# A change to a kernel

A Trainium2 kernel in raw Bass. Each change is traced through the code before it is run; then its result is given, and at the end why.

## The inputs

The reference program's inputs, by name, type and shape:

~~~text
x: float32 [32, 64, 512]
ctx_1024: float32 [32, 64, 128]
mask_SxS2_ff0: float32 [64, 64]
L0_attn_Wq_d: float32 [512, 12]
L0_attn_bq_d: float32 [12]
L0_attn_W_qk: float32 [12, 128]
L0_attn_b_qk: float32 [128]
L0_attn_Wkv_d: float32 [512, 4]
L0_attn_bkv_d: float32 [4]
L0_attn_Wv_u: float32 [4, 512]
L0_attn_bv_u: float32 [512]
L0_attn_Wo: float32 [512, 512]
L0_attn_bo: float32 [512]
L0_ffn_W_up: float32 [512, 512]
L0_ffn_gate_w: float32 [4, 512]
L0_ffn_expert_bias: float32 [4]
L0_ffn_lora_A: float32 [4, 8, 512]
L0_ffn_lora_B: float32 [4, 512, 8]
L1_attn_up_w: float32 [128, 512]
L1_attn_gate_w: float32 [128, 512]
L1_attn_local_point: float32 [128]
L1_attn_local_approx_output: float32 [512, 128]
L1_attn_fuse_weight: float32 [512, 128, 6]
L1_attn_discount_factor: float32 [6]
L1_attn_ffn_gate_w: float32 [1248, 512]
L1_attn_ffn_up_w: float32 [1248, 512]
L1_attn_ffn_down_w: float32 [512, 1248]
L1_xattn_Wq: float32 [64, 64]
L1_xattn_Wk: float32 [64, 64]
L1_xattn_Wv: float32 [64, 64]
L1_xattn_Wskip: float32 [64, 64]
L1_ffn_gate_w: float32 [512, 8]
L1_ffn_up_w: float32 [512, 1024]
L1_ffn_down_w: float32 [1024, 512]
L1_ffn_fc1_w: float32 [512, 256]
L1_ffn_fc2_w: float32 [256, 512]
L1_ffn_expert_w: float32 [256, 256]
L1_ffn_ln_gamma: float32 [512]
L1_ffn_ln_beta: float32 [512]
~~~

## The kernel

This version passes the check below. Parts that the changes do not touch are left out, as marked.

~~~python
import math
from contextlib import ExitStack
import concourse.bass as bass
from concourse import mybir
F32 = mybir.dt.float32
F16 = mybir.dt.float16
BF16 = mybir.dt.bfloat16
ALU = mybir.AluOpType
ACT = mybir.ActivationFunctionType
AX = mybir.AxisListType
NSEQ, S, D = 32, 64, 512
TOK = NSEQ * S
NT = TOK // 128
# ... lines 14 to 16 left out
CH = 128 * TC
# ... lines 18 to 95 left out
def high(act, nc, c, i, t_ready, hi_ready, xt, ps):
# ... lines 97 to 99 left out
def low(v, nc, c, i, hi_ready, xt_ready, xt, ps):
# ... lines 101 to 110 left out
def update_tile(v, nc, held, c, i, ready, x_sum, scale, read, marks, credit=1):
# ... lines 112 to 142 left out
def transpose_unit(nc, pe, held, sems, p_t, prob, u, slot):
    exp_ready, pt_ready, t_ready = sems
    pe.wait_ge(exp_ready, u + 1)
    for b in range(2):
        pe.wait_ge(pt_ready, 2 * u + b + 1)
# ... lines 148 to 159 left out
def low_pt(nc, v, pt_high, pt_ready, pt, p_t, u, slot):
    for b in range(2):
        v.wait_ge(pt_high, 2 * u + b + 1)
        nc.vector.scalar_tensor_tensor(pt[1][:, slot, b, :], p_t[:, b, :], PS, pt[0][:, slot, b, :],
                                       ALU.mult, ALU.subtract).then_inc(pt_ready, 1)
def stage_a(nc, held, a):
    with ExitStack() as es:
# ... lines 167 to 175 left out
        N = NC * 2 * TC
# ... lines 177 to 217 left out
        vb_clear, xn_ready, tr_ready, xt_ready, lat_ready, kf_ready, kh_ready, keys_ready, bd_ready, vt_ready, \
            vb_high, vb_ready, q_ready, q_high, q_low, s_ready, top_ready, m_ready, mx_ready, st_ready, exp_ready, \
            pt_high, pt_ready, v_ready, rec_ready, z_ready, zt_ready, zt_high, zt_low, o_ready, x_read, bn_ready, \
            stats, wc_high, wc_split, x_stats, bd_clear, bd_in, kq_clear, id_ready, pat, cast, wkq_ready, wqk_ready, wv_ready, \
            fold_ready, wvo_read, y_high, y_low, growth_ready, growth_exp, delta_ready, par_v, masks_ready, next_clear, kt_in, cd_in, next_high, next_ks, next_low, next_vb, par_a, par_b, par_c = (sem(n) for n in (
                "vb_clear", "xn_ready", "tr_ready", "xt_ready", "lat_ready", "kf_ready", "kh_ready", "keys_ready",
                "bd_ready", "vt_ready", "vb_high", "vb_ready", "q_ready", "q_high", "q_low", "s_ready", "top_ready",
                "m_ready", "mx_ready", "st_ready", "exp_ready", "pt_high", "pt_ready", "v_ready", "rec_ready",
                "z_ready", "zt_ready", "zt_high", "zt_low", "o_ready", "x_read", "bn_ready", "stats", "wc_high", "wc_split", "x_stats", "bd_clear", "bd_in",
# ... lines 227 to 238 left out
        after = {N: [("P", NC - 1, 1), ("Y", NC - 1, 2)], N + 1: [("P", NC - 1, 2)]}
# ... lines 240 to 252 left out
        held.rs_steps = 4 * NC - 2
# ... lines 254 to 256 left out
        with nc.Block() as block:
# ... lines 258 to 305 left out
            def _(pool):
# ... lines 307 to 326 left out
                def low_p(n):
                    pool.wait_ge(pt_high, n + 1)
                    nc.gpsimd.tensor_tensor(pt[1][:, n % 3, :, :], ex[:, n % 2, :, :], pt[0][:, n % 3, :, :],
                                            ALU.subtract).then_inc(pt_ready, 1)
                put(nc.gpsimd.memset(held.ident[:], 1.0))
                put(nc.gpsimd.memset(held.mhalf[:], -0.5))
                pool.wait_ge(pat, built)
                band(held.ident[:], 0, [[-1, 128]], 1)
                for t in (held.ones[:], sel_a, sel_wv):
                    put(nc.gpsimd.memset(t, 1.0))
                pool.wait_ge(pat, built)
                band(sel_a, 0, [[-DL, 8], [-32, 3]], DL)
                for g in range(2):
                    band(sel_wv[:, :, 16 * g:16 * g + 16].rearrange("p o (s e) -> p o s e", e=8), -8 * DH * g,
                         [[128, 4], [-16 * DH, 2], [-DH, 8]], DH)
                assert built == 13
                for w in vb:
                    nc.gpsimd.memset(w[:], 0.0).then_inc(vb_clear, 1)
                pool.wait_ge(vb_clear, 2)
                for h in range(2):
                    nc.gpsimd.memset(vb[0][64 * h:64 * h + 64, :, :, h, DL:DL + 1], AS).then_inc(vb_clear, 1)
                pool.wait_ge(vb_clear, 4)
                rstd(0)
                put(nc.gpsimd.memset(held.units[:], -AS))
                put(nc.gpsimd.memset(sel_b, 1.0))
                pool.wait_ge(pat, built)
                band(sel_b, 0, [[-DH, 2], [-32, 4]], DH)
                assert built == 17
                rstd(1)
                def rstd_next(c):
                    tiles = slice(TC * c, TC * c + TC)
                    pool.wait_ge(stats, TC * (c + 1))
                    nc.gpsimd.tensor_scalar(held.ve[:, tiles], held.mv[:, tiles, 1], EPS, None,
                                            ALU.add).then_inc(held.rs_ready, 1)
                    pool.wait_ge(held.rs_ready, 2 * NC + 2 * c + 1)
                    nc.gpsimd.tensor_tensor(held.rstd[:, tiles, 0], held.ve[:, tiles], held.mhalf[:, tiles],
                                            ALU.pow).then_inc(held.rs_ready, 1)
                halves = [(slice(64 * h, 64 * h + 64), h) for h in range(2)]
                bn, vn, cn = held.b_bd, held.b_vb, held.b_cd[:, 0, :, :]
                def next_step(m):
                    if m < 2:
# ... lines 368 to 374 stand in the diff
                    elif m in (3, 5):
                        h = (m - 3) // 2
                        pool.wait_ge(kt_in, 256)
                        if h:
                            pool.wait_ge(next_low, h)
                        nc.gpsimd.tensor_scalar(held.b_ks, held.b_kt[:, 0, :, :].rearrange("p k n -> p (k n)"),
                                                held.mask_bs[:, h:h + 1], None, ALU.mult).then_inc(next_ks, 1)
                    elif m in (4, 6):
                        h = (m - 4) // 2
                        pool.wait_ge(next_ks, h + 1)
                        pool.wait_ge(next_high, h + 1)
                        nc.gpsimd.tensor_tensor(bn[1][:, h, :, 0:128], held.b_ks.rearrange("p (k n) -> p k n", k=KB),
                                                bn[0][:, h, :, 0:128], ALU.subtract).then_inc(next_low, 1)
                    elif m == 7:
                        pool.wait_ge(cd_in, 64)
                        nc.gpsimd.tensor_scalar(cn, cn, AS, None, ALU.mult).then_inc(next_vb, 1)
                    elif m == 8:
                        pool.wait_ge(next_vb, 1)
                        pool.wait_ge(pt_ready, N - 2)
                        for r, h in halves:
                            nc.gpsimd.tensor_copy(vn[0][r, 0:2, :, h, 0:DH],
                                                  cn[r].rearrange("p b (g d) -> p b g d", g=G8)).then_inc(next_vb, 1)
                        pool.wait_ge(next_vb, 3)
                    else:
                        pool.wait_ge(pt_ready, N - 1)
                        for r, h in halves:
                            pool.wait_ge(next_vb, 2 + h)
                            nc.gpsimd.tensor_tensor(vn[1][r, 0:2, :, h, 0:DH],
                                                    cn[r].rearrange("p b (g d) -> p b g d", g=G8),
                                                    vn[0][r, 0:2, :, h, 0:DH], ALU.subtract).then_inc(next_vb, 1)
                        pool.wait_ge(next_vb, 5)
# ... lines 406 to 413 stand in the diff
                        rstd(2 + n // 4)
                    if n in (N - 6, N - 3):
                        rstd_next(0 if n == N - 6 else 1)
                rstd_next(2)
                pool.wait_ge(held.rs_ready, 4 * NC - 2)
            @block.vector
            def _(v):
                made = 0
                def step(ins):
                    nonlocal made
                    made += 1
                    ins.then_inc(cast, 1)
                def stats_x(c):
                    v.wait_ge(x_in[c], 16)
                    for i in range(TC):
                        nc.vector.bn_stats(xst[:, i, :], held.X[:, TC * c + i, :]).then_inc(x_stats, 1)
                    v.wait_ge(x_stats, 2 * TC * c + TC)
                    for i in range(TC):
                        nc.vector.bn_aggr(held.mv[:, TC * c + i, :], xst[:, i, :]).then_inc(x_stats, 1)
                    v.wait_ge(x_stats, 2 * TC * c + 2 * TC)
                def norm(c, i):
                    v.wait_ge(held.rs_ready, 2 * c + 2)
                    if TC * c + i >= 2:
                        v.wait_ge(tr_ready, TC * c + i - 1)
                    norm_tile(nc, held, xn[:, i % 2, :], TC * c + i).then_inc(xn_ready, 1)
                def make_keys(c):
                    v.wait_ge(kf_ready, c + 1)
                    if c:
                        v.wait_ge(q_ready, 4 * c)
                    if c >= 2:
                        v.wait_ge(bd_in, 192 * (c - 1))
                    nc.vector.tensor_copy(kh[0:KQ, :], kf[0:KQ, :]).then_inc(kh_ready, 1)
                    v.wait_ge(kh_ready, c + 1)
                    nc.vector.scalar_tensor_tensor(keys[0:KQ, :], kh[0:KQ, :], held.sel_low[0:KQ, 0:1], kf[0:KQ, :],
                                                   ALU.mult, ALU.subtract).then_inc(keys_ready, 1)
                def spread(c, heads):
                    v.wait_ge(keys_ready, c + 1)
                    v.wait_ge(bd_clear, 1 + c % 2)
                    if c >= 2:
                        v.wait_ge(st_ready, 2 * TC * (c - 1))
                    for h in heads:
# ... lines 455 to 481 left out
                def norm_z(t):
# ... lines 483 to 489 left out
                    nc.vector.tensor_tensor(z[:, i, :, :, :], sums[:, :, :, 0:DL],
                                            rec[:].rearrange("p s (h a) -> p s h a", a=1)
                                            .broadcast_to([128, 2, UH, DL]), ALU.mult).then_inc(z_ready, 1)
# ... lines 493 to 598 left out
                def before_peak(c, j):
                    more, tail = c + 1 < NC, c > 0
                    if j == 0 and more:
                        norm(c + 1, 2)
                        norm(c + 1, 3)
# ... lines 604 to 617 left out
                def after_peak(c, j):
# ... lines 619 to 630 left out
                    if j == (6 if c == 0 else 1) and c + 2 < NC:
                        norm(c + 2, 0)
                        norm(c + 2, 1)
# ... lines 634 to 660 left out
                for i in range(TC):
                    norm(0, i)
# ... lines 663 to 676 left out
                norm(1, 0)
                norm(1, 1)
# ... lines 679 to 700 left out
            def _(act):
# ... lines 702 to 722 left out
                def high_z(c):
                    act.wait_ge(zt_ready, c + 1)
                    if c:
                        act.wait_ge(o_ready, TC * c)
                    nc.scalar.activation(zt[0][:], bank(("Z", c, 0)), ACT.Copy, scale=AS).then_inc(zt_high, 1)
# ... lines 728 to 732 left out
                def front(use):
# ... lines 734 to 742 left out
                    if kind == "Z":
                        high_z(c)
# ... lines 745 to 753 left out
                def expo(n):
                    act.wait_ge(st_ready, n + 1)
                    if n >= 2:
                        act.wait_ge(pt_ready, n - 1)
# ... lines 758 to 764 left out
                def delta(b):
                    nc.scalar.activation(
                        bd[96:104, b, :, :, :],
                        held.ident[96:104, 96:104].rearrange("p (a h b) -> p a h b", a=1, b=1).broadcast_to([8, 8, 8, S]),
                        ACT.Copy, scale=SH).then_inc(delta_ready, 1)
# ... lines 770 to 786 left out
                delta(0)
                delta(1)
# ... lines 789 to 816 left out
            def _(pe):
# ... lines 818 to 865 left out
                def turn_z(c):
                    pe.wait_ge(z_ready, TC * c + TC)
                    for i in range(TC):
                        for s in range(2):
                            for g in range(2):
                                r = slice(64 * g, 64 * g + 64)
                                at = 128 * i + 64 * s
                                last = nc.tensor.matmul(bank(("Z", c, 0))[r, at:at + 64],
                                                        z[r, i, s, :, :].rearrange("p h d -> p (h d)"),
                                                        held.ident[r, r], start=True, stop=True)
                    last.then_inc(zt_ready, 1)
# ... lines 877 to 890 left out
                def turn_y(i):
                    pe.wait_ge(z_ready, TC * (NC - 1) + i + 1)
# ... lines 893 to 912 left out
                def front(use):
# ... lines 914 to 927 left out
                    if kind == "Z":
                        turn_z(c)
# ... lines 930 to 977 left out
                def attend(n):
                    c, i, slot = n // 8, n % 8 // 2, n % 2
                    pe.wait_ge(pt_ready, n + 1)
                    pe.wait_ge(vb_ready, 2 * c + 2)
                    if slot == 0 and n:
                        pe.wait_ge(z_ready, n // 2)
# ... lines 984 to 1016 left out
                        for use in chunk_uses(n // 8, n % 8):
                            front(use)
                        keep_warm(light(n // 8, n % 8))
                    else:
                        for use in after[n]:
                            front(use)
                    if n + 1 < N:
                        turn_top(n + 1)
                    if n % 8 == 1 and n // 8 + 1 < NC and n < N:
                        latents(n // 8 + 1, range(2, KB))
                for use in final:
                    front(use)
def part_b(nc, held, a, es):
    p = Part()
    if True:
        def sb(name, shape, dt=F32):
            return es.enter_context(nc.sbuf_tensor("b_" + name, shape, dt))
        def sem(name):
            return held.sems.enter_context(nc.semaphore("b_" + name))
        VC = 2 * (DH + 1)
        N = NC * NU
        xn, xt = held.d_xn, held.d_xt
        kt, bd, ks, cd, vb = held.b_kt, held.b_bd, held.b_ks, held.b_cd, held.b_vb
        top = sb("top", [128, 2, UH], BF16)
        prob = held.wf_hi[:, 0:8 * D].bitcast(F32).rearrange("p (b h k) -> p b h k", b=2, h=UH)
        pt = [w[:, 8 * D:12 * D].rearrange("p (b q n) -> p b q n", b=2, q=2) for w in (held.wf_hi, held.wf_lo)]
        rec = sb("rec", [128, 2, UH])
        o = held.wf_lo[:, 0:4 * D].bitcast(F32).rearrange("p (b k q h d) -> p b k q h d", b=2, k=KB, q=4, h=2)
        p_s, p_t, p_x, p_v = held.p_up, held.p_y[:, 0:2, :], held.p_y[:, 2, :], held.p_y[:, 3, :]
        vb_ready, xn_ready, tr_ready, hi_ready, xt_ready, bd_high, bd_ready, ks_ready, \
            s_ready, top_ready, sub_ready, exp_ready, t_ready, pt_high, pt_ready, v_ready, rec_ready, \
            z_ready, x_ready, bn_ready, stats, nm_ready = (sem(n) for n in (
                "vb_ready", "xn_ready", "tr_ready", "hi_ready",
                "xt_ready", "bd_high", "bd_ready", "ks_ready", "s_ready", "top_ready", "sub_ready", "exp_ready", "t_ready",
                "pt_high", "pt_ready", "v_ready", "rec_ready", "z_ready", "x_ready", "bn_ready", "stats", "nm_ready"))
        kt_in = [sem(f"kt_in_{b}") for b in range(2)]
        cd_in = [sem(f"cd_in_{b}") for b in range(2)]
        VB = 5
        VW = 8
        ctx_b = a["ctx"].rearrange("(b k) n -> k b n", k=S)
        rs_at = held.rs_steps = held.rs_steps + 2
# ... lines 1058 to 1063 stand in the diff
                    t, b = TC * c + i, i % 2
                    sp.wait_ge(bd_high, 2 * t - 2)
                    sp.wait_ge(ks_ready, 2 * t - 2)
                    for k in range(KB):
                        for g in range(2):
                            at = DH * (2 * k + g)
                            sp.dma_start(kt[64 * g:64 * g + 64, b, k, :],
                                         a["ctx_t"][at:at + DH, 128 * t:128 * t + 128]
                                         .rearrange("(a d) n -> a d n", a=1).broadcast_to([4, DH, 128])
                                         ).then_inc(kt_in[b], 16)
                    sp.wait_ge(vb_ready, VB * t + VB)
                    for h in range(2):
                        sp.dma_start(cd[64 * h:64 * h + 64, b, :, :],
                                     ctx_b[:, 2 * t:2 * t + 2, :]).then_inc(cd_in[b], 16)
                for i in range(2, TC):
                    fetch(0, i)
                for c in range(1, NC):
                    for i in range(TC):
                        fetch(c, i)
            def gpsimd(pool):
                late = slice(NT - TC, NT)
                nc.gpsimd.tensor_scalar(held.ve[:, late], held.mv[:, late, 1], EPS, None, ALU.add).then_inc(held.rs_ready, 1)
                pool.wait_ge(held.rs_ready, rs_at - 1)
                nc.gpsimd.tensor_tensor(held.rstd[:, late, 0], held.ve[:, late], held.mhalf[:, late],
                                        ALU.pow).then_inc(held.rs_ready, 1)
                pool.wait_ge(held.rs_ready, rs_at)
                nc.gpsimd.tensor_tensor(held.nmr[:], held.mv[:, :, 0], held.rstd[:, :, 0], ALU.mult).then_inc(nm_ready, 1)
                pool.wait_ge(nm_ready, 1)
                nc.gpsimd.tensor_scalar(held.nmr[:], held.nmr[:], -1.0, None, ALU.mult).then_inc(nm_ready, 1)
                pool.sem_inc(vb_ready, 3 * VB)
                pool.sem_inc(bd_ready, 5)
                def tile(c, i, fresh):
                    t, b = TC * c + i, i % 2
                    for h in range(2):
                        wait_apart(pool, vb_ready if h == 0 else bd_ready, VB * t + 2 * VB if h == 0 else 2 * t + 4,
                                   held.apart)
                        wait_apart(pool, ks_ready, 2 * t + h + 1, held.apart)
                        wait_apart(pool, bd_high, 2 * t + h + 1, held.apart)
                        nc.gpsimd.tensor_tensor(bd[1][:, h, :, 128 * i:128 * i + 128],
                                                ks.rearrange("p (k n) -> p k n", k=KB),
                                                bd[0][:, h, :, 128 * i:128 * i + 128],
# ... lines 1105 to 1142 left out
            def vector(v):
                def norm(t):
# ... lines 1145 to 1154 left out
                        v.wait_ge(sub_ready, n - 1)
                    nc.vector.tensor_reduce(top[:, slot, :],
                                            p_s[:, 2 * slot:2 * slot + 2, :].rearrange("p b (h k) -> p (b h) k", k=S),
                                            AX.X, ALU.max, negate=True).then_inc(top_ready, 1)
                def low_p(n):
                    low_pt(nc, v, pt_high, pt_ready, pt, p_t, n, n % 2)
                def norm_o(n):
                    slot, t = n % 2, n // 2
                    sums = p_v[:, 0:2 * KB * VC].rearrange("p (k q n) -> p k q n", k=KB, n=DH + 1)
                    v.wait_ge(v_ready, VW + n + 1)
                    nc.vector.reciprocal(rec[:, slot, :].rearrange("p (k q) -> p k q", k=KB),
                                         sums[:, :, :, DH]).then_inc(rec_ready, 1)
                    v.wait_ge(rec_ready, n + 1)
                    nc.vector.tensor_tensor(
                        o[:, t % 2, :, 2 * slot:2 * slot + 2, :, :].rearrange("p k q h d -> p k (q h) d"),
                        sums[:, :, :, 0:DH],
                        rec[:, slot, :].rearrange("p (k q a) -> p k q a", k=KB, a=1).broadcast_to([128, KB, 4, DH]),
                        ALU.mult).then_inc(z_ready, 1)
                def add(t):
                    v.wait_ge(z_ready, 2 * t + 2)
                    nc.vector.tensor_tensor(held.X[:, t, :], held.X[:, t, :],
                                            o[:, t % 2, :, :, :, :].rearrange("p k q h d -> p (k q h d)"),
                                            ALU.add).then_inc(x_ready, 1)
                def measure(t):
                    v.wait_ge(x_ready, t + 1)
                    nc.vector.bn_stats(held.st[:, t % TC, :], held.X[:, t, :]).then_inc(bn_ready, 1)
                    v.wait_ge(bn_ready, t + 1)
                    nc.vector.bn_aggr(held.mv[:, t, :], held.st[:, t % TC, :]).then_inc(stats, 1)
                norm(0)
                norm(1)
                low_x(0)
                low_x(1)
                for n in range(-2, N + 2):
                    if n >= N - 2:
                        norm_o(n - 2)
                    if 0 <= n < N:
                        low_p(n)
                    if 2 <= n < N - 2:
                        norm_o(n - 2)
                    if n >= 2 and n % 2:
                        add(n // 2 - 1)
# ... lines 1196 to 1201 stand in the diff
                        low_x(n // 2 + 2)
                    if n >= 4 and n % 2 == 0:
                        measure(n // 2 - 2)
                measure(NT - 1)
            def scalar(act):
                def norm(t):
                    act.wait_ge(nm_ready, 2)
                    act.wait_ge(tr_ready, t - 1)
                    nc.scalar.activation(xn[:, t % 2, :], held.X[:, t, :], ACT.Identity, bias=held.nmr[:, t:t + 1],
                                         scale=held.rstd[:, t, 0:1]).then_inc(xn_ready, 1)
                def high_x(t):
                    tile = slice(128 * (t % TC), 128 * (t % TC) + 128)
                    act.wait_ge(tr_ready, t + 1)
                    if t >= TC:
                        act.wait_ge(s_ready, 2 * (t - TC) + 2)
                    nc.scalar.activation(xt[0][:, :, tile], p_x.rearrange("p (k n) -> p k n", k=KB),
                                         ACT.Copy, scale=XS).then_inc(hi_ready, 1)
                def high_keys(t):
                    tile = slice(128 * (t % TC), 128 * (t % TC) + 128)
                    if t >= 2:
                        act.wait_ge(kt_in[t % 2], 128 * (t // 2))
                    if t >= TC:
                        act.wait_ge(s_ready, 2 * (t - TC) + 2)
                    for h in range(2):
                        nc.scalar.activation(bd[0][:, h, :, tile], kt[:, t % 2, :, :], ACT.Copy,
                                             scale=held.mask_bs[:, h:h + 1]).then_inc(bd_high, 1)
                def keys(t, h):
                    act.wait_ge(bd_ready, 2 * t + 3 + h)
                    nc.scalar.activation(ks, kt[:, t % 2, :, :].rearrange("p k n -> p (k n)"), ACT.Copy,
                                         scale=held.mask_bs[:, h:h + 1]).then_inc(ks_ready, 1)
                def expo(n):
                    slot = n % 2
                    act.wait_ge(sub_ready, n + 1)
                    if n >= 2:
                        act.wait_ge(t_ready, 2 * n - 2)
                    nc.scalar.activation(prob[:, slot, :, :],
                                         p_s[:, 2 * slot:2 * slot + 2, :].rearrange("p b (h k) -> p (b h) k", k=S),
                                         ACT.Exp, scale=DH ** -0.5 / (XS * AS)).then_inc(exp_ready, 1)
                def high_p(n):
                    if n >= 2:
                        act.wait_ge(v_ready, VW + n - 1)
# ... lines 1243 to 1252 left out
                for n in range(-2, N):
                    if n in (N - 6, N - 4):
                        p.c.norm(act, (n - N + 6) // 2)
# ... lines 1256 to 1259 left out
                    if n == N - 2:
                        p.c.high(act, 0)
                        p.c.high(act, 1)
                    if n % 2 == 0 and n // 2 + 3 < NT:
                        norm(n // 2 + 3)
# ... lines 1265 to 1273 left out
            def tensor(pe):
# ... lines 1275 to 1314 left out
                def turn_p(n):
                    pe.wait_ge(exp_ready, n + 1)
                    for q in range(2):
                        if n:
                            pe.wait_ge(pt_ready, 2 * n + q - 1)
# ... lines 1320 to 1324 left out
                def attend(n):
                    slot, t = n % 2, n // 2
                    pe.wait_ge(pt_ready, 2 * n + 2)
                    pe.wait_ge(vb_ready, VB * t + 3 * VB)
                    if n:
                        pe.wait_ge(z_ready, n)
# ... lines 1331 to 1341 left out
                for n in range(-2, N + 1):
# ... lines 1343 to 1350 left out
                    if n == N - 2:
                        p.c.trans(pe, 0)
                        p.c.trans(pe, 1)
                    if n == N - 1:
                        p.c.aux(pe, 0)
                        p.c.main(pe, 0)
# ... lines 1357 to 1360 left out
def part_c(nc, held, a, es):
    def sb(name, shape, dt=F32):
        return es.enter_context(nc.sbuf_tensor("c_" + name, shape, dt))
    def sem(name):
        return held.sems.enter_context(nc.semaphore("c_" + name))
# ... lines 1366 to 1386 left out
    held.rs_d = held.rs_steps - 2 * NC
# ... lines 1388 to 1396 left out
        for c in range(NC):
            for q, t in enumerate(EARLY):
                if TC * c <= t - 2 < TC * c + TC:
                    weights(q)
            rstd_chunk(nc, pool, held, c, stats, held.rs_d + 2 * c)
    def low(v, t):
        v.wait_ge(hi_ready, t + 1)
        nc.vector.scalar_tensor_tensor(
            xt[1][:, t % 2, :, :].rearrange("p k n -> p (k n)"), p_t(t), XS,
            xt[0][:, t % 2, :, :].rearrange("p k n -> p (k n)"), ALU.mult, ALU.subtract).then_inc(xt_ready, 1)
    def gate(v, t):
        k = 4 * t
        v.wait_ge(aux_ready, t + 1)
        nc.vector.scalar_tensor_tensor(logit[:], p_aux(t)[:, 0:EX4], 1.0 / (XS * WS), held.ebias[:],
                                       ALU.mult, ALU.add).then_inc(gated, 1)
        v.wait_ge(gated, k + 1)
        nc.vector.tensor_reduce(top[:, 0:1], logit[:], AX.X, ALU.max).then_inc(gated, 1)
        v.wait_ge(gated, k + 2)
        nc.vector.scalar_tensor_tensor(pick[:], logit[:], top[:, 0:1], held.rank[:],
                                       ALU.is_equal, ALU.mult).then_inc(gated, 1)
        v.wait_ge(gated, k + 3)
        nc.vector.tensor_reduce(top[:, 1:2], pick[:], AX.X, ALU.max).then_inc(gated, 1)
        v.wait_ge(gated, k + 4)
        nc.vector.scalar_tensor_tensor(
            z32[:], pick[:].rearrange("p (e b) -> p e b", b=1).broadcast_to([128, EX4, R8]), top[:, 1:2],
            p_aux(t)[:, EX4:CG].rearrange("p (e r) -> p e r", e=EX4), ALU.is_equal, ALU.mult).then_inc(zp_ready, 1)
    def low_z(v, t):
        v.wait_ge(zh_ready, t + 1)
        nc.vector.scalar_tensor_tensor(zcat[:, t % 2, 2 * RZ:3 * RZ], z32[:].rearrange("p e r -> p (e r)"),
                                       ZS / (XS * WS), zcat[:, t % 2, 0:RZ], ALU.mult, ALU.subtract).then_inc(zl_ready, 1)
    def update(v, t):
        v.wait_ge(out_ready, t + 1)
        nc.vector.scalar_tensor_tensor(held.X[:, t, :], p_out(t), 1.0 / (XS * WS), held.X[:, t, :],
                                       ALU.mult, ALU.add).then_inc(updated, 1)
    def measure(v, t):
        stats_tile(v, nc, held, t // TC, t % TC, updated, t + 1, (held.apart, stats))
    def vector(v, norm_next, low_next):
        rows = slice(RZ, 2 * RZ)
        v.wait_ge(lora_hi, 1)
        nc.vector.scalar_tensor_tensor(held.lora[rows, :], held.lora_raw[rows, :], BS, held.lora[rows, :],
                                       ALU.mult, ALU.subtract).then_inc(lora_lo, 1)
# ... lines 1438 to 1444 stand in the diff
            if t == NT - 2:
                norm_next(0)
                norm_next(1)
            if t:
                measure(v, t - 1)
        low_next(0)
        norm_next(2)
        low_next(1)
        norm_next(3)
        update(v, NT - 1)
        low_next(2)
        low_next(3)
        measure(v, NT - 1)
    def norm(act, t):
        act.wait_ge(held.nmr_ready, 2 * (t // TC) + 2)
        if t >= 2:
            act.wait_ge(t_ready, t - 1)
        nc.scalar.activation(xn[:, t % 2, :], held.X[:, t, :], ACT.Identity, bias=held.nmr[:, t:t + 1],
                             scale=held.rstd[:, t, 0:1]).then_inc(xn_ready, 1)
    def high(act, t):
        act.wait_ge(t_ready, t + 1)
        if t >= 2:
            act.wait_ge(out_ready, t - 1)
        nc.scalar.activation(xt[0][:, t % 2, :, :].rearrange("p k n -> p (k n)"), p_t(t), ACT.Copy,
                             scale=XS).then_inc(hi_ready, 1)
    def high_z(act, t):
        act.wait_ge(zp_ready, t + 1)
        if t >= 2:
            act.wait_ge(zt_ready, t - 1)
        nc.scalar.activation(zcat[:, t % 2, 0:2 * RZ].rearrange("p (a n) -> p a n", a=2),
                             z32[:].rearrange("p e r -> p (e r)").rearrange("p (a n) -> p a n", a=1)
                             .broadcast_to([128, 2, RZ]), ACT.Copy, scale=ZS / (XS * WS)).then_inc(zh_ready, 1)
    def copy_z(act, t):
        act.wait_ge(zt_ready, t + 1)
        if t >= 2:
            act.wait_ge(out_ready, t - 1)
        nc.scalar.activation(zt[:, t % 2, :], p_zt[0:3 * RZ, :], ACT.Copy).then_inc(zc_ready, 1)
    def scalar(act, weights, high_next):
        def piece(t, half):
            if t in EARLY:
                weights[0](EARLY.index(t), half)
            if t - 1 in EARLY:
# ... lines 1487 to 1494 stand in the diff
                high(act, t + 1)
            else:
                high_next(0)
            piece(t, 0)
            high_z(act, t)
            if t + 2 < NT:
                norm(act, t + 2)
            piece(t, 1)
        high_next(1)
        copy_z(act, NT - 1)
        for i in range(2, TC):
            high_next(i)
    def trans(pe, t):
        pe.wait_ge(xn_ready, t + 1)
        if t >= 2:
            pe.wait_ge(xt_ready, t - 1)
        transpose_tile(nc, held, p_t(t), xn[:, t % 2, :]).then_inc(t_ready, 1)
    def aux(pe, t):
        st = [x[:, t % 2, :, :] for x in xt]
        pe.wait_ge(xt_ready, t + 1)
        if t >= 2:
            pe.wait_ge(zp_ready, t - 1)
        for k in range(KB):
            last = mm3(nc, p_aux(t)[:, 0:CG], [x[:, k, :] for x in st], [w[:, k, :] for w in ghl], k == 0, k == KB - 1)
        last.then_inc(aux_ready, 1)
    def main(pe, t):
        st = [x[:, t % 2, :, :] for x in xt]
        if t >= 2:
            pe.wait_ge(updated, t - 1)
        for k in range(KB):
            mm3(nc, p_out(t), [x[:, k, :] for x in st], [w[:, k, :] for w in whl], k == 0, False)
    def turn_z(pe, t):
        if t == 0:
            pe.wait_ge(ident_ready, 1)
        pe.wait_ge(zl_ready, t + 1)
        if t:
            pe.wait_ge(zc_ready, t)
        nc.tensor.matmul(p_zt[0:3 * RZ, :], zcat[:, t % 2, :], ident_h[:], start=True, stop=True).then_inc(zt_ready, 1)
    def delta(pe, t):
        if t == 0:
            pe.wait_ge(lora_lo, 1)
# ... lines 1536 to 1542 stand in the diff
            else:
                turn_next(0)
            aux(pe, t)
            delta(pe, t - 1)
            main(pe, t)
        turn_next(1)
        turn_z(pe, NT - 1)
# ... lines 1550 to 1556 stand in the diff
    if True:
        def sb(name, shape, dt=F32):
            return es.enter_context(nc.sbuf_tensor(name, shape, dt))
        def sem(name):
            return held.sems.enter_context(nc.semaphore("d_" + name))
        NH = 3
        NF = len(FB)
        delta = sb("d_delta", [128, CH])
        keep = sb("d_keep", [128, CH])
        p_up, p_y = held.p_up, held.p_y
        xn_ready, t_ready, hi_ready, xt_ready, up_ready, terms_in, sg_ready, keep_ready, val_ready, \
            hh_ready, h_ready, down_done, y_ready, y_read, stats = (sem(n) for n in (
                "xn_ready", "t_ready", "hi_ready", "xt_ready", "up_ready", "terms_in", "sg_ready",
                "keep_ready", "val_ready", "hh_ready", "h_ready", "down_done", "y_ready", "y_read", "stats"))
        NU = 1 + NF
        NV = DND - 1
        both = (held.wd_hi, held.wd_lo)
        rows = [128] * (G6 + 1) + [n for _, n in FB]
        raw, wd_in = held.wd_raw, held.wd_in
        wd_high, wd_split, wf_split, wd_scaled = sem("wd_high"), sem("wd_split"), sem("wf_split"), sem("wd_scaled")
        wf_in = [sem(f"wf_in_{b}") for b in range(2)]
        beside = {2: 6, 4: 7, 6: 8, 7: 9, 8: 10, 9: 11, 10: 12, 11: 13, 12: 14, 13: 15}
        assert sorted(beside.values()) == list(range(len(EARLY), NP_D))
        def pieces_to(column):
            return (column - 1) // PD + 1
        xn, xt, hid, sg, hf, term = held.d_xn, held.d_xt, held.d_hid, held.d_sg, held.d_hf, held.d_term
        d = Part()
        if True:
            def sync(sp):
                e = d.e
                for q in range(2):
                    sp.dma_start(raw[:, q, :], a["w_d"][:, PD * q:PD * q + PD]).then_inc(wd_in[q], 16)
                e.fetch_weights(sp)
                for q in range(2, NP_D):
                    sp.wait_ge(wd_split, q - 1)
                    sp.dma_start(raw[:, q % 2, :], a["w_d"][:, PD * q:PD * q + PD]).then_inc(wd_in[q % 2], 16)
                sp.wait_ge(wd_split, NP_D)
                for q in range(NP_F):
                    if q >= 2:
                        sp.wait_ge(wf_split, 3 * q - 3)
                    sp.dma_start(raw[:, q % 2, 0:PF], a["w_f"][:, PF * q:PF * q + PF]).then_inc(wf_in[q % 2], 16)
# ... lines 1598 to 1628 left out
            def vector(v):
# ... lines 1630 to 1639 left out
                def norm(c, i):
# ... lines 1641 to 1644 left out
                def prepare(c):
                    norm(c, 2)
                    norm(c, 3)
                    for i in range(TC):
                        low(v, nc, c, i, hi_ready, xt_ready, xt, p_up)
                def values(c, weights, last=False):
                    v.wait_ge(terms_in, 2 * c + 2)
                    nc.vector.tensor_scalar(keep[:], delta[:], 2.5, None, ALU.is_le).then_inc(keep_ready, 1)
                    v.wait_ge(keep_ready, 3 * c + 1)
                    nc.vector.scalar_tensor_tensor(keep[:], delta[:], -2.5, keep[:], ALU.is_ge,
                                                   ALU.mult).then_inc(keep_ready, 1)
                    for d in range(DND):
                        n = rows[d]
                        if last and 12 <= d < 15:
                            v.wait_ge(down_done, DND * c + NH + G6 + 1)
                            e.norm(v, d - 12)
                        if d == 0:
                            value = term[:, 0, :]
                        elif d <= G6:
# ... lines 1664 to 1672 left out
                            nc.vector.scalar_tensor_tensor(value, before, held.growth[:, d - 1:d], delta[:],
# ... lines 1674 to 1685 left out
                        if not last and d in (DND - 4, DND - 3):
                            norm(c + 1, d - DND + 4)
# ... lines 1688 to 1698 left out
                c_part.vector(v, norm_next, lambda i: low(v, nc, 0, i, hi_ready, xt_ready, xt, p_up))
# ... lines 1700 to 1725 left out
            def scalar(act):
# ... lines 1727 to 1731 left out
                def prepare(c):
                    for i in range(TC):
                        high(act, nc, c, i, t_ready, hi_ready, xt, p_up)
                def values(c, weights):
# ... lines 1736 to 1738 left out
                    nc.scalar.activation(delta[:], p_up[:, 1, :], ACT.Identity, bias=held.nlp[:, 0:1],
# ... lines 1740 to 1762 left out
                c_part.scalar(act, (lambda q, half: high_first(act, q, half), lambda q, half: scale_first(act, q, half)),
                              lambda i: high(act, nc, 0, i, t_ready, hi_ready, xt, p_up))
# ... lines 1765 to 1855 left out
def part_e(nc, held, a, es):
# ... lines 1857 to 1861 left out
    def sem(name):
        return held.sems.enter_context(nc.semaphore("e_" + name))
# ... lines 1864 to 1883 left out
    clear, w_in, wkq_ready, wkq_in, m_ready, keys_ready, xn_ready, s_ready, top_ready, exp_ready, \
        sum_ready, den_ready, prob_ready, t_ready, pt_ready, o_ready, o_read, stats, w2_in, w2_ready, w2_copy, \
        w2_split = (sem(n) for n in (
            "clear", "w_in", "wkq_ready", "wkq_in", "m_ready", "keys_ready", "xn_ready", "s_ready", "top_ready",
            "exp_ready", "sum_ready", "den_ready", "prob_ready", "t_ready", "pt_ready", "o_ready",
# ... lines 1889 to 1892 left out
    held.rs_e = held.rs_steps
# ... lines 1894 to 1938 left out
    def norm(v, t):
# ... lines 1940 to 1962 left out
    def vector(v, norm_next):
        for w in range(2, NT):
            if w >= 3:
                soft(v, w - 1)
            if w + 1 < NT:
                norm(v, w + 1)
# ... lines 1969 to 2007 left out
    def values(act, t):
# ... lines 2009 to 2011 left out
        nc.scalar.activation(pt[:, t % 2, :, :], held.p_y[:, 0:2, :], ACT.Copy).then_inc(pt_ready, 1)
# ... lines 2013 to 2053 left out
    def transposes(pe, t):
# ... lines 2055 to 2057 left out
        else:
            pe.wait_ge(pt_ready, t)
# ... lines 2060 to 2064 left out
    def output(pe, t):
# ... lines 2066 to 2068 left out
        pe.wait_ge(pt_ready, t + 1)
# ... lines 2070 to 2083 left out
    e.norm, e.soft, e.total, e.update, e.scores, e.fold_values, e.values, e.output, e.transposes = \
        norm, soft, total, update, scores, fold_values, values, output, transposes
    e.sync, e.gpsimd, e.vector, e.scalar, e.tensor = sync, gpsimd, vector, scalar, tensor
    return e
def part_f(nc, held, a, out, es, e):
    if True:
        def sb(name, shape, dt=F32):
            return es.enter_context(nc.sbuf_tensor("f_" + name, shape, dt))
        def sem(name):
            return held.sems.enter_context(nc.semaphore("f_" + name))
# ... lines 2094 to 2096 left out
        at = 16 * D
# ... lines 2098 to 2118 left out
        held.rs_f = held.rs_steps
        held.rs_steps += 2 * NC
        f = Part()
        if True:
# ... lines 2123 to 2177 left out
            def vector(v):
# ... lines 2179 to 2185 left out
                def prepare(c):
                    norm_next(c, 2)
                    norm_next(c, 3)
                    for i in range(TC):
                        low(v, nc, c, i, hi_ready, xt_ready, xt, p_up)
# ... lines 2191 to 2232 left out
                def low_x(i):
                    low(v, nc, 0, i, hi_ready, xt_ready, xt, f.turned)
# ... lines 2235 to 2274 left out
            def scalar(act):
                def front(c, first=False):
                    for i in range(TC):
                        high(act, nc, c, i, t_ready, hi_ready, xt, f.turned if first else p_up)
# ... lines 2279 to 2414 left out
    held.d_xn, held.d_xt, held.d_hid, held.d_sg, held.d_hf, held.d_term = xn, xt, hid, sg, hf, term
def stages_bcdef(nc, held, a, out):
    with ExitStack() as es:
        held.p_up = es.enter_context(nc.psum_tensor("p_up", [128, 4, D], F32))
        held.p_y = es.enter_context(nc.psum_tensor("p_y", [128, TC, D], F32))
        held.nmr = es.enter_context(nc.sbuf_tensor("nmr", [128, NT], F32))
        held.nmr_ready = held.sems.enter_context(nc.semaphore("nmr_ready"))
# ... lines 2422 to 2463 left out
def build(nc, a, out):
    held = Held()
    with ExitStack() as es:
        def sb(name, shape, dt=F32):
            return es.enter_context(nc.sbuf_tensor(name, shape, dt))
        held.sems = es
        held.used_up = []
        held.apart = es.enter_context(nc.semaphore("apart"))
        held.rs_ready = es.enter_context(nc.semaphore("rs_ready"))
        held.rs_steps = 0
        held.X = sb("X", [128, NT, D])
        held.mv = sb("mv", [128, NT, 2])
        held.st = sb("st", [128, TC, 6])
        held.mvc = sb("mvc", [128, TC, 2])
        held.ve = sb("ve", [128, NT])
        held.rstd = sb("rstd", [128, NT, 1])
        held.mhalf = sb("mhalf", [128, NT])
        held.ident = sb("ident", [128, 128])
        held.ones = sb("ones", [128, 128])
        held.onehot = sb("onehot", [128, 128], BF16)
        held.ident16 = sb("ident16", [128, 128], BF16)
        held.mask_a = sb("mask_a", [96, 8])
        held.mask_b = sb("mask_b", [128, 2])
        held.mask_bs = sb("mask_bs", [128, 2])
        held.mk01 = sb("mk01", [128, S], BF16)
        held.mk2 = sb("mk2", [128, S], BF16)
        held.nlp = sb("nlp", [128, 1])
        held.growth = sb("growth", [128, G6])
        held.gam = sb("gam", [128, D])
        held.bet = sb("bet", [128, D])
        held.ebias = sb("ebias", [128, EX4])
        held.rank = sb("rank", [128, EX4])
        held.wd_hi = sb("wd_hi", [128, DW], F16)
        held.wd_lo = sb("wd_lo", [128, DW], F16)
        at = 2048
# ... lines 2499 to 2503 left out
        held.b_bd = [views["bd_" + n].rearrange("p (h k t) -> p h k t", h=2, k=KB) for n in ("high", "low")]
        held.b_vb = [views["vb_" + n].rearrange("p (b g h d) -> p b g h d", b=2 * TC, g=G8, h=2) for n in ("high", "low")]
        held.b_kt = views["kt"].bitcast(F32).rearrange("p (b k n) -> p b k n", b=2, k=KB)
        held.b_ks = views["ks"].bitcast(F32)
        held.b_cd = views["cd"].bitcast(F32).rearrange("p (a b n) -> p a b n", a=2, b=2)
        held.wd_raw = sb("wd_raw", [128, 2, PD])
        held.wd_in = [es.enter_context(nc.semaphore(f"wd_in_{b}")) for b in range(2)]
        held.wc_hi, held.wc_lo = (held.wd_hi[:, DW - n * CW:DW - n * CW + CW] for n in (2, 1))
        held.lora_raw = held.wd_hi[:, DW - 2 * CW - 2 * D:DW - 2 * CW].bitcast(F32)
        held.lora = held.wd_hi[:, DW - 2 * CW - 3 * D:DW - 2 * CW - 2 * D]
# ... lines 2514 to 2526 left out
        held.wf_hi = sb("wf_hi", [128, FW], F16)
        held.wf_lo = sb("wf_lo", [128, FW], F16)
# ... lines 2529 to 2576 left out
~~~

## The check

Each version is built for the chip and then run in the instruction-level simulator with its race detector on. The run must end, and the outputs must be finite and agree with the reference within bounds. A version can fail by a data race, a semaphore race, a deadlock, NaN or inf, wrong values, a read of memory that it has not written, or a refusal by the build. The simulator fills memory that was never written with NaN and refuses most reads of bytes that still belong to an earlier tile. The race detector takes semaphore waits and drains, with what follows from them, as order. Queue order serves between TensorE's matmuls and transposes, except in the row-tile case below; on another engine it does not order a compute instruction's write after an earlier compute instruction's read, whatever the distance. It also counts as data races, when nothing orders them, two engines on one PSUM bank and 32-partition quadrant, reads included; two matmuls from different row tiles of one tiling mode into one bank and quadrant; and two Pool instructions in which different Q7 cores both read or both write the same 16 partitions, the cores being counted from each operand's start partition. A wait on an engine's compute instruction covers its earlier compute instructions. Most reads of SBUF or PSUM bytes last written under another tensor's name are refused, padding included.

## Change 1, to the kernel above

~~~diff
--- before.py
+++ after.py
@@ -368,7 +368,7 @@
                         nc.gpsimd.memset(vn[m], 0.0).then_inc(next_clear, 1)
                     elif m == 2:
                         pool.wait_ge(next_clear, 2)
-                        pool.wait_ge(pt_ready, N - 15)
+                        pool.wait_ge(pt_ready, N - 12)
                         for r, h in halves:
                             nc.gpsimd.memset(vn[0][r, :, :, h, DH:DH + 1], AS).then_inc(next_clear, 1)
                         pool.wait_ge(next_clear, 4)
@@ -406,8 +406,8 @@
                         pool.wait_ge(next_low, 2)
                 for n in range(N):
                     low_p(n)
-                    if n in (12, 14, 16):
-                        next_step((n - 12) // 2)
+                    if n in (10, 18, 19):
+                        next_step({10: 0, 18: 1, 19: 2}[n])
                     if 24 <= n < 31:
                         next_step(n - 21)
                     if n in (2, 5):
@@ -1058,6 +1058,7 @@
         held.rs_c = rs_at
         held.rs_steps += 2 * NC
         held.b_done = v_ready, VW + N
+        held.b_outputs = z_ready, N
         if True:
             def sync(sp):
                 def fetch(c, i):
@@ -1196,6 +1197,8 @@
                     if n == N - 2:
                         p.c.low(v, 0)
                         p.c.low(v, 1)
+                    if n == N - 1:
+                        p.c.gate(v, 0)
                     if n + 2 < N:
                         peak(n + 2)
                     if n >= 0 and n % 2 == 0 and n // 2 + 2 < NT:
@@ -1438,7 +1441,7 @@
         for t in range(NT):
             if t:
                 update(v, t - 1)
-            gate(v, t)
+                gate(v, t)
             if 1 <= t < NT - 1:
                 low(v, t + 1)
             low_z(v, t)
@@ -1487,8 +1490,8 @@
                 weights[1](EARLY.index(t - 1), half)
         nc.scalar.activation(ident_h[:], held.ident[:], ACT.Copy).then_inc(ident_ready, 1)
         nc.scalar.activation(held.lora[0:3 * RZ, :], held.lora_raw[0:3 * RZ, :], ACT.Copy, scale=BS).then_inc(lora_hi, 1)
+        high_z(act, 0)
         norm(act, 2)
-        high_z(act, 0)
         for t in range(1, NT):
             copy_z(act, t - 1)
             if t + 1 < NT:
@@ -1536,7 +1539,13 @@
         pe.wait_ge(zc_ready, t + 1)
         nc.tensor.matmul(p_out(t), zt[:, t % 2, :], held.lora[0:3 * RZ, :], start=False, stop=True).then_inc(out_ready, 1)
     def tensor(pe, turn_next):
-        for t in range(1, NT):
+        trans(pe, 2)
+        aux(pe, 1)
+        pe.wait_ge(*held.b_outputs)
+        main(pe, 1)
+        turn_z(pe, 0)
+        delta(pe, 0)
+        for t in range(2, NT):
             turn_z(pe, t - 1)
             if t + 1 < NT:
                 trans(pe, t + 1)
@@ -1550,7 +1559,7 @@
         turn_next(2)
         delta(pe, NT - 1)
         turn_next(3)
-    p.low, p.norm, p.trans, p.high, p.aux, p.main = low, norm, trans, high, aux, main
+    p.low, p.norm, p.trans, p.high, p.aux, p.main, p.gate = low, norm, trans, high, aux, main, gate
     p.gpsimd, p.vector, p.scalar, p.tensor = gpsimd, vector, scalar, tensor
     return p
 def part_d(nc, held, a, es, c_part):
~~~

### Trace

1. The diff, hunk by hunk.
 - Stage A Pool, `next_step(2)`: the wait on `pt_ready` goes from N-15 to N-12.
 - Stage A Pool loop: steps 0, 1, 2 run at n = 10, 18, 19 instead of 12, 14, 16 (memsets of `held.b_vb`, semaphore `next_clear`).
 - Part B: new name `held.b_outputs = z_ready, N`.
 - Part B Vector: `p.c.gate(v, 0)` at n == N-1 (PSUM `p_aux(0)`, SBUF `logit`, `top`, `pick`, `z32`, semaphores `gated`, `zp_ready`).
 - Part C Vector: `gate(v, t)` moves under `if t:`.
 - Part C Scalar: `high_z(act, 0)` goes before `norm(act, 2)`.
 - Part C TensorE: trip t = 1 is unrolled as trans(2), aux(1), wait `b_outputs`, main(1), turn_z(0), delta(0); the loop starts at 2.
 - `p.gate` is exported.

2. Constants. TOK = 2048, so NT = 16. `n // 8` as the chunk gives TC = 4, NC = 4, N = 32 in stage A. N-15 = 17 matched n = 16, because `low_p(n)` brings `pt_ready` to n+1. N-12 = 20 matches n = 19: `low_p(19)` has been issued ahead on the same queue. Pool does not wait for its own future.

3. Does the half-partition memset of step 2 collide with a full-partition Pool instruction on other cores? The Trainium skill page "GPSIMD Engine Reference" says consecutive Pool instructions are no barrier between cores. Before the halves stand `pool.wait_ge(next_clear, 2)`, covering both memsets, and the `pt_ready` wait for 20, covering `low_p(19)` and everything earlier. After them stands `next_clear` 4, before `low_p(20)`. With the old 17 it would have failed; with 20 the pair is ordered.

4. Is memset 0 at n = 10 too early for an older reader of those bytes? The layout of `views` is left out. `low_p(10)` waits `pt_high` 11, so the exponentials of units 0 to 10 are done, and with them the scores of chunk 1; weights read per chunk are still needed in chunks 2 and 3 in either version. No printed line reads `b_vb` bytes between units 10 and 12. Steps 3 to 9 still run from n = 24, after `next_clear` 4. Nothing printed makes a hazard; a hidden alias cannot be decided.

5. Does Vector's `gate(v, 0)` at n = N-1 deadlock? It waits `aux_ready` 1, given by `p.c.aux(pe, 0)` at PE's n = N-1. PE must first pass `turn_p(N-1)`: `exp_ready` N and `pt_ready` up to 2N-2, the latter from `low_p(N-2)`, one Vector trip before. An `attend(N-2)` ahead of it would need `z_ready` N-2, from `norm_o(N-3)`, which Vector issues at the top of trip N-1 because n >= N-2. aux(0) itself waits `xt_ready` 1, from `p.c.low(v, 0)` at trip N-2. All precede the gate on Vector. `norm_o(N-2)` and `norm_o(N-1)` come after it and need only attends that do not wait on the gate. No cycle.

6. Are the gate's operands ready and free? `logit`, `top`, `pick` are written before they are read, each step behind a `gated` wait 1, 2, 3, 4 with k = 0. `held.ebias` and `held.rank` are loaded on lines left out; `aux_ready` brings PE's knowledge and, through `exp_ready`, Scalar's through `expo(N-1)`. The removed predecessor is `v.wait_ge(lora_hi, 1)`, whose subject is `held.lora`, which the gate does not touch. `scalar_tensor_tensor` with one PSUM input and SBUF otherwise is the same legal form as before. `z32` is indexed as its own tensor; its declaration is left out.

7. PE unrolled trip. trans(2) waits `xn_ready` 3 and `xt_ready` 1. `xn_ready` 3 comes from `norm(act, 2)`, now issued after `high_z(act, 0)`, which waited `zp_ready` 1. A wait on Scalar's instruction covers its earlier ones, so gate(0) has finished reading `p_aux(0)` before aux(1) writes. Even if both aux outputs lay in one bank, this pair would be ordered. `p_t(2)` was last read by low(0), covered by `xt_ready` 1.

8. Could aux(1) or main(1) write a bank that part B still uses? Formerly `zl_ready` in turn_z(0) covered all of Vector's part B. Now, of Vector's reads of PSUM in part B, only those of norm_o(N-1) remain possibly in flight, and it reads PSUM only in `p_v = held.p_y[:, 3, :]`. Other part B banks: `p_up` is free after `exp_ready` N, `p_y[:, 0:2]` after the `pt_ready` 2N wait of attend(N-1), and `p_x` after the transposes' reads. `pe.wait_ge(*held.b_outputs)` waits z_ready 32; norm_o increments once per unit, 32 times, so it ends and covers both reads before main(1). Of aux(1) and main(1), only aux(1) precedes that wait; the map of `p_aux` is left out. The wait's position fits `p_out(1)` being `p_v`, and `turn_next(1)` to `turn_next(3)` following the aux uses fits `p_aux` in `p_up`.

9. main(1) now runs before delta(0), while the group in `p_out(0)` is open. Does main(1)'s start clear that group? The Trainium skill page "PSUM — Partial Sum Buffer" says the start clears the whole 2 KiB bank. `p_out(t)` holds D = 512 fp32, a full bank. main(t) waits `updated` t-1 only from t = 2, so outputs alternate between two banks, and even the older main(1) had no wait for update(0). The partial sum survives.

10. Which waits depended on turn_z(0) preceding aux(1)? Formerly `aux_ready` 2 implied `zl_ready` 1, so gate(1) could overwrite `z32` after low_z(0). Now aux(1) goes first. Is gate(1)'s write of `z32` unordered after low_z(0)'s read? Vector runs `update(v, 0)` before it: `out_ready` 1 comes from delta(0), which waited `zc_ready` 1, from copy_z(0), which waited `zt_ready` 1, from turn_z(0), which waited `zl_ready` 1. The chain closes it, and high_z(0)'s read through `zh_ready` too.

11. Cycle check in part C. gate(0) is already issued; Scalar does ident, lora, high_z(0), norm(2); Vector does lora_lo, low_z(0) after `zh_ready` 1; PE trans(2), aux(1), main(1), turn_z(0); Scalar copy_z(0); PE delta(0); Vector update(0), gate(1); Scalar high(2) after `out_ready` 1; Vector low(2), low_z(1). Then t = 2 on PE: turn_z(1) has `zl_ready` 2, trans(3) has `xt_ready` 2, main(2) has `updated` 1. At t = 15 the branch calls `turn_next(0)` as before. high(2) overwrites `xt[0]` slot 0 after aux(0) and main(0), covered by delta(0). Counts of `gated` stay 4t.

12. Weighing: no fault is found on printed lines. The riskiest new access is gate(1)'s write of `z32`, closed by `update(v, t - 1)` ahead of it; next is main(1) into part B's value bank, closed by the `b_outputs` wait. What remains open is the hidden layout of `views` and `p_aux`. The forecast is a pass.

Verdict before the run: it passes the check (chance of passing: 83 in 100).

### Result

The version passed the check. It also gave the right result on a Trainium2 chip.

## Why change 1 passed

A near version failed with a data race:

~~~text
RaceCondition: Serialization hazard (Pool instruction with Q7 core 4 writing SBUF partitions 64-79 then Pool instruction with Q7 core 0 writing SBUF partitions 64-79): the earlier instruction is Pool instruction #56 and engine Pool is only synchronized with Pool instructions through #55 when the current instruction issues; two Q7 cores both reading, or both writing, the same 16 SBUF partitions at the same time can corrupt data and hang the Pool engine (seen on trn2 hardware). Make the Pool engine wait for the earlier instruction's completion before it issues the current one.
Earlier instruction:
[cut]
~~~

From that version to this one:

~~~diff
--- before.py
+++ after.py
@@ -369,5 +369,5 @@
                     elif m == 2:
                         pool.wait_ge(next_clear, 2)
-                        pool.wait_ge(pt_ready, N - 15)
+                        pool.wait_ge(pt_ready, N - 12)
                         for r, h in halves:
                             nc.gpsimd.memset(vn[0][r, :, :, h, DH:DH + 1], AS).then_inc(next_clear, 1)
~~~

The change moves the half-partition memsets of step 2 from the trip n = 16 to n = 19. There the instruction issued just before them is `low_p(19)`, a Pool `tensor_tensor` on the `pt` tiles, which increments `pt_ready` to 20. The second memset, on `slice(64, 128)`, starts at partition 64, so by the message's counting from the operand's start, core 0 writes partitions 64-79, which core 4 writes in a preceding instruction that starts at partition 0.

`pool.wait_ge(next_clear, 2)` covers the full memsets of steps 0 and 1, but step 1 now runs at n = 18, before `low_p(19)`. Only `pool.wait_ge(pt_ready, N - 12)`, that is 20, covers `low_p(19)`. In the near version the wait was N - 15 = 17, met once `low_p(16)` had completed. Its message says that Pool was synchronized only through #55 while #56 was still open; #56 is `low_p(19)`, the only full-partition Pool instruction issued between the memset of step 1, which `next_clear` covers, and the memsets of step 2, and the later writer is the memset of the upper half. The two versions differ in that one line.

In the kernel before the change the step ran at n = 16, where 17 was exactly the count of `low_p(16)`. The rule comes from the message; the GPSIMD page supports it by saying that consecutive Pool instructions are no barrier between cores.

The trace in hindsight. The forecast was right. Steps 2 and 3 decided it: 20 equals the count after `low_p(19)`, and step 3 said of the old 17 that "it would have failed", which the near version's run bears out.

One clause is false, in step 4: the exponentials of units 0 to 10 do not bring "the scores of chunk 1", because by `n // 8` chunk 1 is units 8 to 15, so its later units are not covered. The verdict did not rest on that clause. Recounted: N = 32, N - 15 = 17, N - 12 = 20, and `norm_o` increments `z_ready` 32 times.

Step 4 rested on the left-out layout of `views`, and step 8 partly on the left-out map of `p_aux`, where it inferred `p_up` from the placing of `turn_next`. The pass settles both doubts for the simulator; the chip run gave a right result. Step 6 left the loading of `held.ebias` and `held.rank` and the shape of `z32` to unprinted lines.

To carry over. When a Pool instruction whose operand starts at a partition other than 0 is moved to a later trip of a loop, recompute the count it waits for, so that it covers the Pool instructions now issued before it with which different Q7 cores both read or both write the same 16 partitions.
